# A change to a kernel

A Trainium2 kernel in raw Bass. Each change is traced through the code before it is run; then its result is given, and at the end why.

## The inputs

From the reference program:

~~~python
kernel_name = 'mk_vit_tower_d1_tok_img768_r4_baa32f'
~~~

The reference program's inputs, by name, type and shape:

~~~text
x: float32 [128, 3, 64, 64]
L0_tok_W: float32 [192, 768]
L0_tok_b: float32 [192]
L0_attn_W_attn: float32 [192, 576]
L0_attn_b_attn: float32 [576]
L0_attn_W_proj: float32 [192, 192]
L0_attn_b_proj: float32 [192]
L0_ffn_norm_scale: float32 [192]
L0_ffn_gate_w: float32 [16, 192]
L0_ffn_gate_b: float32 [16]
L0_ffn_mlp1_w: float32 [16, 768, 192]
L0_ffn_mlp1_b: float32 [16, 768]
L0_ffn_mlp2_w: float32 [16, 192, 384]
L0_ffn_mlp2_b: float32 [16, 192]
~~~

## The kernel

This version passes the check below. Parts that the changes do not touch are left out, as marked.

~~~python
import math
from contextlib import ExitStack
import numpy as np
import concourse.bass as bass
from concourse import mybir
ALU = mybir.AluOpType
ACT = mybir.ActivationFunctionType
AX_X = mybir.AxisListType.X
F32 = mybir.dt.float32
BF16 = mybir.dt.bfloat16
I32 = mybir.dt.int32
U32 = mybir.dt.uint32
P = 128
# ... lines 14 to 17 left out
DIM = 192
# ... lines 19 to 28 left out
LIMIT, ALPHA = 7.0, 1.702
# ... lines 30 to 52 left out
GLU_B, LIN_B = 3 * INNER, 3 * INNER + ICH
# ... lines 54 to 81 left out
    put("grow", REGION)
    put("tile", FINAL - 1 - p[:, None])
    put("next", FINAL - p[:, None])
    put("past", -P * (FINAL - 1 - p[:, None]))
    put("row", P - p[:, None])
    put("pad", TOKENS + p[:, None])
    put("before", p[:, None] < p[None, :])
    put("token", p[:, None] + P * np.arange(TILES)[None, :])
    put("tie", (EXPERTS - 1 - np.arange(EXPERTS)[None, :]) / EXPERTS)
    put("owed", ADDS_FROM + 16 * ((p[:, None] + EARLY) // ADDS))
    put("tile_e", EARLY - 1 - p[:, None])
    put("next_e", EARLY - p[:, None])
    put("spot_e", P * (EARLY - 1 - p[:, None]) + P)
    put("heads", p[:, None] + REGION * np.arange(ADDS)[None, :])
    put("owed_e", ADDS_FROM + 16 * (p[:, None] // ADDS))
    return c
def build(nc, x, consts, w_tok, b_tok, w_qkv, b_qkv, w_proj, nscale, w_gate, b_gate,
          w1, b1, w2, b2, out):
    routed = nc.dram_tensor("routed_rows", (SPARE + P, ROW), F32, kind="Internal").ap()
    with ExitStack() as ctx:
        def sb(name, shape, dt=F32):
            return ctx.enter_context(nc.sbuf_tensor(name, shape, dt))
        def bank(name):
            return ctx.enter_context(nc.psum_tensor(name, [P, 512], F32))
        def sem(name):
            return ctx.enter_context(nc.semaphore(name))
        banks = [bank(f"bank{i}") for i in range(8)]
        cst = sb("cst", [P, C_N])
        def const(name, rows=P):
            a, b = C_COLS[name]
            return cst[0:rows, a:b]
        ident = const("ident")
        w1_sb = sb("w1_sb", [P, EXPERTS, W1_N])
        w2_sb = sb("w2_sb", [P, EXPERTS, ICH, DIM])
        wtok_sb = sb("wtok_sb", [P, PCH, DIM])
        wqkv_all = sb("wqkv_sb", [P, 1160])
        wqkv_sb = wqkv_all[0:HALF + 1, 0:6 * DIM].rearrange("p (c f) -> p c f", c=2)
        wproj_sb = sb("wproj_sb", [P, YCH, DIM])
        wgate_sb = sb("wgate_sb", [HALF + 1, 2, EXPERTS])
        b2_sb = sb("b2_sb", [EXPERTS, DIM])
        b1_sb = sb("b1_sb", [2 * ICH * EXPERTS, P])
        btok_bc = sb("btok_bc", [P, DIM])
        nscale_bc, normed = sb("nscale_bc", [P, DIM]), sb("normed", [P, DIM])
        spare_w = sb("spare_w", [P, 1])
        ones_bf = sb("ones_bf", [P, P], BF16)
        before_bf = sb("before_bf", [P, P], BF16)
        token_i, head_i = sb("token_i", [P, TILES], I32), sb("head_i", [P, ADDS], I32)
        zero_row = sb("zero_row", [P, ROW])
        h0 = sb("h0", [P, TILES, DIM])
        base = h0
# ... lines 132 to 137 stand in the diff
        rope_c, rope_s = sb("rope_c", [P, 2 * DIM]), sb("rope_s", [P, 2 * DIM])
        qk = sb("qk", [P, 2 * DIM])
        qT = sb("qT", [HALF, 2, P])
        k_spread_all = sb("k_spread", [P, 2, IMGS, HH * SEQ])
        k_spread = k_spread_all[0:HALF].rearrange("p c i (h k) -> p c (i h k)", h=HH).rearrange(
            "p c (j h i k) -> p c j h i k", j=PAIRS, h=HH, i=2)
        half_s, sc1, sc2, prob = (sb(n, [P, HEADS, SEQ]) for n in ("half_s", "sc1", "sc2", "prob"))
        rmax, rsum, rinv = (sb(n, [P, HEADS]) for n in ("rmax", "rsum", "rinv"))
        rinv_own = sb("rinv_own", [P, 2, HEADS])
        p_pair = sb("p_pair", [P, HEADS, 2, SEQ])
        pT = sb("pT", [P, HEADS, GROUP])
        p_spread = sb("p_spread", [P, HEADS, P])
        yT = sb("yT", [P, YCH, P])
        h1 = sb("h1", [P, DIM])
        stats2, mv2 = sb("stats2", [P, 6]), sb("mv2", [P, 2])
        eps2, power2, ve2, roots = (sb(n, [P, 2]) for n in ("eps2", "power2", "ve2", "roots"))
        gain, shift = sb("gain", [P, 1]), sb("shift", [P, 2])
        packet = [sb(f"packet{i}", [P, ROW]) for i in range(PACKETS)]
        tT = sb("tT", [HALF + 1, 2, P])
        top_v, top_i = sb("top_v", [P, 8]), sb("top_i", [P, 8], U32)
        top_d, top_e, top_w = sb("top_d", [P, TOPK]), sb("top_e", [P, TOPK]), sb("top_w", [P, TOPK])
        esum, einv = sb("esum", [P, 1]), sb("einv", [P, 1])
        onehot = sb("onehot", [P, TOPK, EXPERTS])
        onehot_w = sb("onehot_w", [P, TOPK, EXPERTS])
        onehot_r = sb("onehot_r", [P, TOPK, EXPERTS])
        combT = sb("combT", [EXPERTS, P])
        chosen = sb("chosen", [P, EXPERTS], BF16)
        chosen_before = sb("chosen_before", [P, EXPERTS], BF16)
        place = sb("place", [P, EXPERTS])
        row_i = [sb(f"row_i{i}", [P, TOPK], I32) for i in range(PACKETS)]
        cnt = sb("cnt", [P, EXPERTS])
        cnt_i, cnt_i2 = sb("cnt_i", [P, EXPERTS], I32), sb("cnt_i2", [P, EXPERTS], I32)
        ntile, tend = sb("ntile", [P, EXPERTS]), sb("tend", [P, EXPERTS])
        passed = sb("passed", [P, EXPERTS])
        of_tile = sb("of_tile", [P, 11])
        ends_at = sb("ends_at", [P, EXPERTS])
        key, first, begun, mine = (sb(n, [P, EXPERTS]) for n in ("key", "first", "begun", "mine"))
        inside, at_row, at_mine = (sb(n, [P, EXPERTS]) for n in ("inside", "at_row", "at_mine"))
        left, lefts, numbers = (sb(n, [P, EXPERTS]) for n in ("left", "lefts", "numbers"))
        above, above_n = (a[:, 0:EXPERTS * EXPERTS].rearrange("p (e f) -> p e f", e=EXPERTS) for a in (rope_c, rope_s))
        pad_to = sb("pad_to", [P, SLOTS], I32)
        table_i = sb("table_i", [1, 4, SLOTS], I32)
        ones_f = sb("ones_f", [P, EXPERTS])
        full_i, full_i2 = sb("full_i", [P, EXPERTS], I32), sb("full_i2", [P, EXPERTS], I32)
        full, fend, fjump = sb("full", [P, EXPERTS]), sb("fend", [P, EXPERTS]), sb("fjump", [P, EXPERTS])
        fpassed, fends_at, fjumped = (sb(n, [P, EXPERTS]) for n in ("fpassed", "fends_at", "fjumped"))
        of_early = sb("of_early", [P, 8])
        capped, taken = sb("capped", [P, EXPERTS + 1]), sb("taken", [P, EXPERTS + 1])
        NX = 16
        NY = 8
        rows = [wtok_sb[:].rearrange("p c d -> p (c d)")[:, ROW * i:ROW * (i + 1)] for i in range(5)]
        rows += [x_sb[i][:, 4:6, :].rearrange("p c t -> p (c t)")[:, 0:ROW] for i in range(2)]
        rows += [wproj_sb[:].rearrange("p c d -> p (c d)")[:, ROW * i:ROW * (i + 1)] for i in range(2)]
        rows += [pT[:].rearrange("p h q -> p (h q)")[:, 0:ROW], p_pair[:].rearrange("p h i k -> p (h i k)")[:, 0:ROW]]
        rows += [a[:, 0:ROW] for a in (rope_c, rope_s, qk)]
        rows += [k_spread_all[:, i].rearrange("p i a -> p (i a)")[:, INNER:INNER + ROW] for i in range(2)]
        rT = [sb(f"rT{i}", [P, 2, P]) for i in range(2)]
        w1_now = [sb(f"w1_now{i}", [P, W1_N]) for i in range(2)] + [wqkv_all[:, 0:W1_N]]
        row_w = sb("row_w", [P, NX])
        row_to = sb("row_to", [P, NY], I32)
        gate_act = [k_spread_all[:, b].rearrange("p i a -> p (i a)")[:, 0:INNER] for b in range(2)]
        lin = [v_sb[:, b, 0:INNER] for b in range(2)]
        act_sb = [p_spread[:, ICH * b:ICH * (b + 1), :] for b in range(4)]
        y_out = [x_sb[b // 2][:, 2 * (b % 2):2 * (b % 2) + 2, :].rearrange("p c t -> p (c t)")[:, 0:DIM]
                 for b in range(4)]
        y_out += [a[:].rearrange("p h k -> p (h k)") for a in (half_s, sc1, sc2, prob)]
        ps_e, ps_b = banks[0][:, 0:DIM], banks[0][:, 256:256 + DIM]
        ps_qk = banks[1][:, 0:2 * DIM]
        def turned(b, a, rows=HALF):
            return banks[b][0:rows, a:a + 2 * P].rearrange("p (c t) -> p c t", c=2)
        ps_yT = banks[2][:, 0:YCH * P].rearrange("p (c t) -> p c t", c=YCH)
        ps_r, ps_cnt = banks[2][:, 384:384 + EXPERTS], banks[2][:, 416:416 + EXPERTS]
        ps_qT, ps_g = turned(3, 0), banks[3][:, 256:256 + EXPERTS]
        ps_kT = turned(4, 0)
        ps_v, ps_p = banks[5][:, 0:DIM], banks[5][:, 256:256 + DIM]
        ps_xT, ps_tT = turned(6, 0), turned(6, 256)
        ps_s, ps_cT = banks[7][:, 0:HEADS * GROUP], banks[7][0:EXPERTS, 384:384 + P]
        ps_b_late, ps_r_late, ps_cnt_late = banks[6][:, 0:DIM], banks[5][:, 0:EXPERTS], banks[5][:, 32:32 + EXPERTS]
        ps_full, ps_etab = banks[2][:, 432:432 + EXPERTS], banks[4][0:1, 256:256 + 4 * EARLY]
        ps_r_drain, ps_cT_drain = banks[1][:, 0:EXPERTS], banks[6][0:EXPERTS, 0:P]
        ps_tab, ps_valid = banks[7][0:1, 0:4 * FINAL], banks[7][:, 384:384 + FINAL]
        ps_b1 = banks[4][:, 0:2 * ICH * EXPERTS]
        ps_glu, ps_lin = [banks[0], banks[1]], [banks[2], banks[3]]
        ps_rT, ps_rT_early = [turned(4, 0, P), turned(5, 0, P)], [turned(b, a, P) for b in (4, 2) for a in (0, 256)]
        ps_yo = [banks[6][:, 0:DIM], banks[7][:, 0:DIM]]
        consts_in, wtok_in, wqkv_in, wsmall_in = sem("consts_in"), sem("wtok_in"), sem("wqkv_in"), sem("wsmall_in")
        btok_in = sem("btok_in")
        x_in = [sem("x_in0"), sem("x_in1")]
# ... lines 226 to 232 stand in the diff
                 "ve2_ready roots_ready base_ready gain_ready shift_ready normed_ready t_row_ready t_turned "
                 "tT_ready gated top_v_ready top_i_ready top_d_ready top_e_ready einv_ready top_w_ready "
                 "onehot_ready onehot_w_ready comb_ready token_ready chosen_ready ranked comb_turned "
                 "combT_ready b2_done base_full place_ready onehot_r_ready row_i_ready "
                 "chosen_before_ready").split()
        s = {n: sem(n) for n in names}
        scattered = [sem(f"scattered{i}") for i in range(PACKETS)]
        early_counted, early_step, early_turned, early_ready = (
            sem(n) for n in ("early_counted", "early_step", "early_turned", "early_ready"))
        counted, table_step, table_turned, pad_to_ready, table_ready, heads_out = (
            sem(n) for n in ("counted", "table_step", "table_turned", "pad_to_ready", "table_ready", "heads_out"))
        rows_in = [sem(f"rows_in{i}") for i in range(NX)]
        r_names = ("rows_turned rT_ready w1_ready noted first_done gate_ready lin_ready clip_ready act_ready "
                   "experts_done row_to_ready y_out_ready").split()
        r = {n: sem("r_" + n) for n in r_names}
        added = [sem(f"r_added{i}") for i in range(ADDS)]
        def wait(eng, semaphore, count):
            if not (isinstance(count, int) and count <= 0):
                eng.wait_ge(semaphore, count)
        def rows_out(t, buf):
            return (t - buf) * 16 * TOPK // PACKETS
        def alone(eng):
            eng.nop(nofuse=True)
        def unrolled(stages, tiles, step):
            for n in range(tiles + stages - 1):
                step(lambda k: n - k if 0 <= n - k < tiles else None,
                     lambda k, back=0: min(max(n - back - k + 1, 0), tiles), n)
        def bias_of(t):
            return ps_b_late if t >= TILES - 3 else ps_b
        def ranks_of(t):
            return ps_r_late if t >= TILES - 2 else ps_r_drain if t >= TILES - 5 else ps_r
        def turned_weights_of(t):
            return ps_cT_drain if TILES - 5 <= t < TILES - 3 else ps_cT
        def pipeline(eng, stages, tiles, step, unroll, looped=None, begin=0):
            first = -(-stages // unroll) * unroll
            last = first + ((looped or tiles) - first) // unroll * unroll
            def written_out(n):
                step(lambda k: n - k if 0 <= n - k < tiles else None,
                     lambda k, back=0: min(max(n - back - k + 1, 0), tiles), n)
            for n in range(begin, first):
                written_out(n)
            with eng.Fori(first, last - unroll + 1, unroll) as n0:
                for u in range(unroll):
                    step(lambda k: n0 + (u - k), lambda k, back=0: n0 + (u - k + 1 - back), u)
            for n in range(last, tiles + stages - 1):
                written_out(n)
        def owed_to(j, buf):
            if isinstance(j, int):
                return ADDS_FROM + 16 * (j // ADDS + 1) if j >= 0 else 0
            return (j - buf % ADDS) * (16 // ADDS) + (ADDS_FROM + 16)
# ... lines 283 to 288 left out
        def slots_of(pair, n):
            if pair is None:
# ... lines 291 to 295 left out
        def _(sp):
# ... lines 297 to 309 left out
            def load_x(t, buf):
                wait(sp, s["embedded"], t - 1)
# ... lines 312 to 349 left out
            sp.wait_ge(s["embedded"], TILES)
# ... lines 351 to 373 left out
        def _(pe):
# ... lines 375 to 378 left out
            def embed(t, buf, loads):
# ... lines 380 to 382 left out
                last.then_inc(s["embedded"], 1)
# ... lines 384 to 399 left out
            def qk_product(t):
                pe.wait_ge(s["xnT_ready"], t + 1)
# ... lines 402 to 507 left out
            def drain_turn(t):
                bank_free(("tT_ready", t), ("xnT_ready", TILES), ("combT_ready", min(t - 1, TILES - 3)))
# ... lines 510 to 513 left out
            def drain_bias(t):
                bank_free(("base_full", t), ("h0_ready", TILES))
# ... lines 516 to 564 left out
            def step(tile, seen, n):
# ... lines 566 to 568 left out
                if 1 < n < FILLING:
                    bank_free(("h0_ready", n))
                    embed(n, par, 16 * (n // 2 + 1))
                if tile(1) is not None:
                    bank_free(("xnT_ready", seen(1, 1)), ("tT_ready", seen(5, 1)))
                    turn_halves(tile(1), ps_xT, xn, "xn_ready", "xn_turned")
                if tile(2) is not None:
# ... lines 576 to 579 left out
                if tile(5) is not None:
                    bank_free(("tT_ready", seen(5, 1)), ("xnT_ready", seen(1)))
# ... lines 582 to 587 left out
                if tile(1) is not None:
                    bank_free(("rope_s_ready", seen(1, 1)))
                    qk_product(tile(1))
                if tile(6) is not None:
# ... lines 592 to 600 left out
                if tile(4) is not None:
                    bank_free(("h1_ready", seen(4, 1)), ("v_ready", seen(1, 1)))
                    project(tile(4))
                if tile(0) is not None and n >= FILLING:
                    t = tile(0)
                    bank_free(("h0_ready", seen(0, 1)), ("base_full", seen(6, 1)))
                    embed(t, par, 16 * (t // 2 + 1))
                if n == 0:
                    embed(0, 0, 16)
                    bank_free(("h0_ready", 1))
# ... lines 611 to 618 left out
                if tile(5) is not None:
                    bank_free(("top_i_ready", seen(5, 1)), ("qT_ready", seen(2)))
                    gate(tile(5))
                if tile(2) is not None:
                    bank_free(("sc1_ready", seen(2, 1)), ("combT_ready", seen(6)))
                    scores(tile(2))
                if tile(6) is not None:
                    bank_free(("base_full", seen(6, 1)), ("h0_ready", seen(0)))
# ... lines 627 to 633 left out
                if tile(1) is not None:
                    bank_free(("v_ready", seen(1, 1)), ("h1_ready", seen(4)))
                    v_product(tile(1))
                if tile(3) is not None:
# ... lines 638 to 679 left out
        def _(act):
# ... lines 681 to 689 left out
            def spread_keys(t):
                act.wait_ge(s["k_turned"], t + 1)
                wait(act, s["scores_done"], t)
                for h in range(HH):
                    last = nc.scalar.activation(
                        k_spread[:, :, :, h], ps_kT.rearrange("p c (j i k) -> p c j i k", j=PAIRS, i=2),
                        ACT.Copy, scale=const("head", HALF)[:, h:h + 1])
# ... lines 697 to 704 left out
            def gate(j, buf):
# ... lines 706 to 708 left out
                for c in range(ICH):
                    a = c * P
                    last = nc.scalar.activation(gate_act[b][:, a:a + P], ps_glu[b][:, a:a + P], ACT.Silu,
                                                bias=weights_of(j, buf)[:, GLU_B + c:GLU_B + c + 1], scale=ALPHA)
# ... lines 713 to 723 left out
            def note_weight(j, buf, expert):
                wait(act, r["y_out_ready"], j - NX + 1)
                nc.scalar.activation(row_w[:, buf:buf + 1], rows[buf][:, bass.ds(expert + W_AT, 1)], ACT.Copy,
                                     scale=1.0 / ALPHA).then_inc(r["noted"], 1)
# ... lines 728 to 734 left out
            def step(tile, seen, n):
                if tile(3) is not None:
# ... lines 737 to 741 left out
                if tile(1) is not None:
                    move(tile(1), xnT[0:HALF], ps_xT, "xn_turned", "v_done", "xnT_ready")
                if tile(2) is not None:
# ... lines 745 to 750 left out
                def turn_t():
                    if tile(5) is not None:
# ... lines 753 to 755 left out
                def turn_comb():
                    if tile(6) is not None:
                        move(tile(6), combT[:], turned_weights_of(tile(6)), "comb_turned", "b2_done", "combT_ready")
                if n <= TILES:
                    turn_t()
                    if tile(4) is not None:
                        turn_y(tile(4))
                    if tile(2) is not None:
                        spread_keys(tile(2))
                    turn_comb()
                    if tile(3) is not None:
                        spread_probs(tile(3))
                elif n == TILES + 1:
                    turn_y(last - 2)
                    turn_t()
                    spread_keys(last)
                    spread_probs(last - 1)
                    turn_comb()
                elif n == TILES + 2:
                    turn_y(last - 1)
                    turn_t()
                    spread_probs(last)
                    turn_y(last)
                    turn_comb()
                else:
                    turn_t()
                    turn_comb()
                    if n == TILES + 4:
                        act.wait_ge(s["proj_done"], TILES)
                        turned_early(1)
                        early[2] = expert_of(2)
                        copy_w1(2, 2, early[2])
                if tile(4) is not None:
                    t = tile(4)
                    act.wait_ge(s["shift_ready"], t + 1)
                    act.wait_ge(s["gain_ready"], t + 1)
                    wait(act, s["t_row_ready"], t)
                    nc.scalar.activation(normed[:], h1[:], ACT.Identity, bias=shift[:, 0:1], scale=roots[:, 0:1]
                                         ).then_inc(s["normed_ready"], 1)
                    nc.scalar.activation(h0[:, t, :], h1[:], ACT.Identity, bias=shift[:, 1:2], scale=gain[:]
                                         ).then_inc(s["base_ready"], 1)
                if n == TILES + 2:
                    act.wait_ge(early_ready, 1)
                    act.wait_ge(setup_dve, 5)
                    act.wait_ge(experts_in, 16 * LOADS_E * EXPERTS)
                    for j in range(2):
                        early[j] = expert_of(j)
                        copy_w1(j, j, early[j])
                if tile(5) is not None:
                    t = tile(5)
# ... lines 806 to 811 stand in the diff
                    nc.scalar.activation(spare_w[:], spare_w[:], ACT.Silu)
                    for j in range(3, EARLY):
                        early[j] = expert_of(j)
            unrolled(STAGES, TILES, step)
            gate(0, 0)
            copy_w1(3, 3, early[3])
            gate(1, 1)
            copy_w1(4, 4, early[4])
            gate(2, 2)
            copy_w1(5, 5, early[5])
            turned_early(2)
            gate(3, 3)
            for j in range(EARLY):
                note_weight(j, j, early[j])
            gate(4, 4)
            gate(5, 5)
            act.wait_ge(table_ready, 1)
            new = [(j, j) for j in (EARLY, EARLY + 1)]
            experts = [expert_of(j) for j, buf in new]
            for at, e in zip(new, experts):
                copy_w1(*at, e)
            for at in new:
                turned_rows(*at)
            for at, e in zip(new, experts):
                note_weight(*at, e)
            def r_step(pair, seen, n):
                new, old = slots_of(pair(0), n), slots_of(pair(1), n - 1)
                experts = [act.value_load(table_i[0:1, 0, bass.ds(j, 1)], min_val=0, max_val=EXPERTS - 1)
                           for j, buf in new]
                for at in old[0:1]:
                    gate(*at)
                for at, e in list(zip(new, experts))[0:1 if old else 2]:
                    copy_w1(*at, e)
                for at in new:
                    turned_rows(*at)
                for at in old[1:2]:
                    gate(*at)
                if old:
                    for at, e in list(zip(new, experts))[1:2]:
                        copy_w1(*at, e)
                for at, e in zip(new, experts):
                    note_weight(*at, e)
            pipeline(act, R_STAGES, R_PAIRS, r_step, NX // 2, SLOTS // 2, EARLY_PAIRS + 1)
        @block.vector
        def _(dve):
            V = nc.vector
            V.memset(chosen_before[:], 0.0).then_inc(s["chosen_before_ready"], 1)
            dve.wait_ge(setup_pool, 3)
            dve.wait_ge(consts_in, 16)
            V.tensor_copy(before_bf[:], const("before")).then_inc(setup_dve, 1)
            V.tensor_copy(head_i[:], const("heads"))
            V.tensor_copy(token_i[:], const("token")).then_inc(setup_dve, 1)
            pke = [P, TOPK, EXPERTS]
            phk = [P, HEADS, SEQ]
            def h0_of(t):
                return h0[:, bass.ds(t, 1), :].rearrange("p a d -> p (a d)")
            def scale_norm():
                dve.wait_ge(wsmall_in, 16 * 6)
                V.tensor_scalar(nscale_bc[:], nscale_bc[:], T_SCALE, None, ALU.mult).then_inc(setup_dve, 1)
                dve.wait_ge(setup_dve, 3)
            def embed_add(t):
                dve.wait_ge(s["embedded"], t + 1)
                if t == 0:
                    dve.wait_ge(btok_in, 16)
                V.tensor_tensor(h0_of(t), ps_e, btok_bc[:], ALU.add).then_inc(s["h0_ready"], 1)
            def embed_stats(t):
                dve.wait_ge(s["h0_ready"], t + 1)
# ... lines 879 to 892 stand in the diff
                cos = const("cos").unsqueeze(1).to_broadcast([P, 2 * HEADS, HD])
                sin = const("sin").rearrange("p (f u) -> p f u", u=2).unsqueeze(1).to_broadcast(
                    [P, 2 * HEADS, HD // 2, 2])
                V.tensor_tensor(rope_c[:].rearrange("p (h d) -> p h d", d=HD),
                                ps_qk.rearrange("p (h d) -> p h d", d=HD), cos, ALU.mult
                                ).then_inc(s["rope_c_ready"], 1)
                V.tensor_tensor(rope_s[:].rearrange("p (h f u) -> p h f u", h=2 * HEADS, u=2),
                                view[:, :, :, ::-1], sin, ALU.mult).then_inc(s["rope_s_ready"], 1)
            def rope_add(t):
                dve.wait_ge(s["rope_s_ready"], t + 1)
                wait(dve, s["k_turned"], t)
                V.tensor_tensor(qk[:], rope_c[:], rope_s[:], ALU.add).then_inc(s["qk_ready"], 1)
            def score_first(t):
                dve.wait_ge(s["scores_done"], t + 1)
                of_pair = ps_s.rearrange("p (h i k) -> p h i k", h=HEADS, i=2)
                V.scalar_tensor_tensor(half_s[:], of_pair[:, :, 0], const("own")[:, 0:1],
                                       const("causal").unsqueeze(1).to_broadcast(phk), ALU.mult, ALU.add
                                       ).then_inc(s["half_s_ready"], 1)
            def score_second(t):
                of_pair = ps_s.rearrange("p (h i k) -> p h i k", h=HEADS, i=2)
                dve.wait_ge(s["half_s_ready"], t + 1)
                V.scalar_tensor_tensor(sc1[:], of_pair[:, :, 1], const("own")[:, 1:2], half_s[:], ALU.mult, ALU.add
                                       ).then_inc(s["sc1_ready"], 1)
            def score_max(t):
                dve.wait_ge(s["sc1_ready"], t + 1)
                V.tensor_reduce(rmax[:], sc1[:], AX_X, ALU.max).then_inc(s["rmax_ready"], 1)
            def score_minus_max(t):
                dve.wait_ge(s["rmax_ready"], t + 1)
                wait(dve, s["prob_ready"], t)
                V.tensor_tensor(sc2[:], sc1[:], rmax[:].unsqueeze(2).to_broadcast(phk), ALU.subtract
                                ).then_inc(s["sc2_ready"], 1)
            def prob_sum(t):
                dve.wait_ge(s["prob_ready"], t + 1)
                V.tensor_reduce(rsum[:], prob[:], AX_X, ALU.add).then_inc(s["rsum_ready"], 1)
            def prob_inverse(t):
                dve.wait_ge(s["rsum_ready"], t + 1)
                V.reciprocal(rinv[:], rsum[:]).then_inc(s["rinv_done"], 1)
            def prob_inverse_own(t):
                dve.wait_ge(s["rinv_done"], t + 1)
                wait(dve, s["p_pair_ready"], 2 * t)
                V.tensor_tensor(rinv_own[:], rinv[:].unsqueeze(1).to_broadcast([P, 2, HEADS]),
                                const("odd").unsqueeze(2).to_broadcast([P, 2, HEADS]), ALU.mult
                                ).then_inc(s["rinv_ready"], 1)
            def normalise(t):
                dve.wait_ge(s["rinv_ready"], t + 1)
                for i in range(2):
                    V.tensor_tensor(p_pair[:, :, i], prob[:], rinv_own[:, i].unsqueeze(2).to_broadcast(phk), ALU.mult
                                    ).then_inc(s["p_pair_ready"], 1)
            def turn_probs(t):
                dve.wait_ge(s["p_pair_ready"], 2 * (t + 1))
# ... lines 943 to 945 left out
            def attn_add(t):
# ... lines 947 to 949 left out
                V.tensor_tensor(h1[:], ps_p, h0_of(t), ALU.add).then_inc(s["h1_ready"], 1)
# ... lines 951 to 958 left out
            def norm2(t):
                dve.wait_ge(s["normed_ready"], t + 1)
                wait(dve, scattered[t % PACKETS], rows_out(t, t % PACKETS))
                V.tensor_tensor(packet[t % PACKETS][:, 0:DIM], normed[:], nscale_bc[:], ALU.mult
# ... lines 963 to 967 left out
            def top_index(t):
# ... lines 969 to 972 left out
                V.tensor_scalar(top_d[:], top_v[:, 0:TOPK], top_v[:, 0:1], None, ALU.subtract
# ... lines 974 to 987 left out
            def top_weights(t):
                dve.wait_ge(s["einv_ready"], t + 1)
                V.tensor_scalar(top_w[:], top_e[:], einv[:], None, ALU.mult).then_inc(s["top_w_ready"], 1)
            def weigh_experts(t):
                dve.wait_ge(s["top_w_ready"], t + 1)
                V.tensor_tensor(onehot_w[:], onehot[:], top_w[:].unsqueeze(2).to_broadcast(pke), ALU.mult
# ... lines 994 to 1008 left out
            def place_chosen(t):
                dve.wait_ge(s["place_ready"], t + 1)
                V.tensor_tensor(onehot_r[:], onehot[:], place[:].unsqueeze(1).to_broadcast(pke), ALU.mult
# ... lines 1012 to 1034 left out
            def product(j, buf):
# ... lines 1036 to 1039 left out
                V.scalar_tensor_tensor(act_sb[buf % 4].rearrange("p c t -> p (c t)"), gate_act[b], SILU_LIMIT, lin[b],
                                       ALU.min, ALU.mult).then_inc(r["act_ready"], 1)
            def weigh(j, buf):
# ... lines 1043 to 1048 left out
                V.tensor_scalar(y_out[buf % NY], ps_yo[buf % 2], row_w[:, buf:buf + 1], None, ALU.mult
# ... lines 1050 to 1057 left out
            def early_counts():
# ... lines 1059 to 1064 left out
                etab(3, V.tensor_tensor_scan, fend[:], ones_f[:], full[:], 0.0, ALU.mult, ALU.add)
                etab(3, V.tensor_scalar, fjump[:], full[:], -float(P), float(REGION), ALU.mult, ALU.add)
                etab(4, V.tensor_scalar, fpassed[:], fend[:], const("tile_e"), None, ALU.is_le)
                etab(4, V.tensor_scalar, fends_at[:], fend[:], const("next_e"), None, ALU.is_equal)
                etab(4, V.tensor_scalar, capped[:, 1:EXPERTS + 1], fend[:], float(EARLY), float(P), ALU.min, ALU.mult)
                assert early_made[0] == EARLY_SOON
            def early_table():
                etab(6, V.tensor_tensor, fjumped[:], fpassed[:], fjump[:], ALU.mult)
                etab(6, V.tensor_reduce, e_column[4], fpassed[:], AX_X, ALU.add)
                etab(7, V.tensor_reduce, e_column[7], fends_at[:], AX_X, ALU.max)
                etab(8, V.tensor_tensor, taken[:, 0:EXPERTS], capped[:, 1:EXPERTS + 1], capped[:, 0:EXPERTS], ALU.subtract)
                etab(9, V.tensor_reduce, e_column[5], fjumped[:], AX_X, ALU.add)
                etab(10, V.tensor_scalar, e_column[0], e_column[4], float(EXPERTS - 1), None, ALU.min)
                etab(11, V.scalar_tensor_tensor, e_column[2], e_column[7], 16.0, const("owed_e"), ALU.mult, ALU.add)
# ... lines 1079 to 1085 left out
            def first_biases():
# ... lines 1087 to 1089 left out
                V.tensor_scalar(w1_sb[:, :, GLU_B:GLU_B + ICH], b1_now[:, :, 0], ALPHA, None, ALU.mult).then_inc(setup_dve, 1)
                V.tensor_scalar(w1_sb[:, :, LIN_B:LIN_B + ICH], b1_now[:, :, 1], 1.0, None, ALU.add).then_inc(setup_dve, 1)
            def step(tile, seen, n):
                def at(stage, work, *buf):
                    if tile(stage) is not None:
                        work(tile(stage), *buf)
                if n < FILLING:
                    at(0, embed_add)
                    at(0, embed_stats)
                    at(0, embed_aggr)
                at(6, mark_experts)
                at(6, choose_experts)
                at(3, prob_sum)
                at(6, top_weights)
                at(3, prob_inverse)
                at(3, prob_inverse_own)
                at(6, weigh_experts)
                if n >= TILES:
                    at(3, normalise)
                at(6, combine)
                at(6, note_token)
                at(1, rope_products)
                at(3, turn_probs)
                if n == TILES + 1:
                    early_counts()
                if n > TILES + 1:
                    at(6, place_all)
                    at(6, place_chosen)
                    at(6, place_sum)
                if n == TILES + 2:
                    early_table()
                if n < TILES + 3:
                    at(4, attn_add)
                    at(4, attn_stats)
                    if n < TILES + 2:
                        at(6, place_all)
                    at(4, attn_aggr)
                at(1, rope_add)
                if n < TILES + 2:
                    at(6, place_chosen)
                    at(6, place_sum)
                if n == TILES + 2:
                    early_done()
                    first_biases()
                    at(4, norm2)
                    attn_add(TILES - 1)
                    attn_stats(TILES - 1)
                    attn_aggr(TILES - 1)
                if n >= FILLING:
                    at(0, embed_add)
                    at(0, embed_stats)
                at(5, top_max)
                if n >= FILLING:
                    at(0, embed_aggr)
                at(5, top_index)
                at(2, score_first)
                at(2, score_second)
# ... lines 1147 to 1153 stand in the diff
                if n < TILES + STAGES - 2:
                    at(6, add_bias)
            unrolled(STAGES, TILES, step)
            made = [0]
            def tab(needs, op, *args):
                if needs:
                    dve.wait_ge(table_step, needs)
                op(*args).then_inc(table_step, 1)
                made[0] += 1
            column = [of_tile[:, i:i + 1] for i in range(11)]
            pee = [P, EXPERTS, EXPERTS]
            linear(0, 0)
            dve.wait_ge(counted, 1)
            tab(0, V.scalar_tensor_tensor, cnt_i[:], ps_cnt_late, float(P - 1), taken[:, 0:EXPERTS], ALU.add, ALU.subtract)
            tab(0, V.tensor_tensor, cnt[:, 0:EXPERTS], ps_cnt_late, taken[:, 0:EXPERTS], ALU.subtract)
            tab(1, V.tensor_scalar, cnt_i2[:], cnt_i[:], P.bit_length() - 1, None, ALU.logical_shift_right)
            tab(2, V.tensor_tensor, key[:], cnt[:, 0:EXPERTS], const("tie"), ALU.add)
            tab(3, V.tensor_copy, ntile[:], cnt_i2[:])
            tab(4, V.tensor_tensor, above, key[:].unsqueeze(1).to_broadcast(pee), key[:].unsqueeze(2).to_broadcast(pee), ALU.is_ge)
            tab(6, V.tensor_tensor, above_n, above, ntile[:].unsqueeze(1).to_broadcast(pee), ALU.mult)
            tab(7, V.tensor_reduce, tend[:], above_n, AX_X, ALU.add)
            tab(8, V.tensor_tensor, first[:], tend[:], ntile[:], ALU.subtract)
            tab(8, V.tensor_scalar, passed[:], tend[:], const("tile"), None, ALU.is_le)
            tab(8, V.tensor_scalar, ends_at[:], tend[:], const("next"), None, ALU.is_equal)
            tab(9, V.tensor_scalar, begun[:], first[:], const("tile"), None, ALU.is_le)
            tab(9, V.tensor_scalar, inside[:], first[:], -float(P), const("past"), ALU.mult, ALU.subtract)
            tab(12, V.tensor_tensor, mine[:], begun[:], passed[:], ALU.subtract)
            tab(13, V.scalar_tensor_tensor, at_row[:], inside[:], -float(P), const("region"), ALU.add, ALU.add)
            tab(13, V.tensor_tensor, left[:], cnt[:, 0:EXPERTS], inside[:], ALU.subtract)
            linear(1, 1)
            product(0, 0)
            tab(15, V.tensor_tensor, at_row[:], at_row[:], taken[:, 0:EXPERTS], ALU.add)
            tab(17, V.tensor_tensor, at_mine[:], at_row[:], mine[:], ALU.mult)
            tab(17, V.tensor_tensor, lefts[:], left[:], mine[:], ALU.mult)
            tab(17, V.tensor_tensor, numbers[:], const("expert"), mine[:], ALU.mult)
            tab(11, V.tensor_reduce, column[7], ends_at[:], AX_X, ALU.max)
            tab(14, V.tensor_reduce, column[5], mine[:], AX_X, ALU.add)
            tab(18, V.tensor_reduce, column[4], at_mine[:], AX_X, ALU.add)
            tab(19, V.tensor_reduce, column[3], lefts[:], AX_X, ALU.add)
            tab(20, V.tensor_reduce, column[0], numbers[:], AX_X, ALU.add)
            tab(22, V.scalar_tensor_tensor, column[9], column[5], 0.5, column[7], ALU.is_lt, ALU.max)
            tab(24, V.scalar_tensor_tensor, column[1], column[3], float(P), column[4], ALU.min, ALU.add)
            tab(26, V.scalar_tensor_tensor, column[2], column[9], 16.0, const("owed"), ALU.mult, ALU.add)
            tab(28, V.tensor_scalar, column[10], column[2], -16.0, None, ALU.add)
            assert made[0] == TABLE_STEPS
            add_bias(TILES - 1)
            product(1, 1)
            dve.wait_ge(table_turned, 1)
            V.tensor_copy(table_i[:, :, EARLY:SLOTS], ps_tab.rearrange("p (a j) -> p a j", a=4)).then_inc(table_ready, 1)
            V.tensor_scalar(pad_to[:, EARLY:SLOTS], ps_valid, const("row"), const("pad"), ALU.is_lt, ALU.mult
# ... lines 1204 to 1214 left out
            for j in range(2, EARLY):
                weigh(j, j)
            dve.wait_ge(table_ready, 1)
            dve.wait_ge(pad_to_ready, 1)
            def r_step(pair, seen, n):
                for at in slots_of(pair(1), n - 1):
                    linear(*at)
                    product(*at)
                for at in [] if isinstance(pair(2), int) and pair(2) < EARLY_PAIRS else slots_of(pair(2), n - 2):
                    weigh(*at)
            pipeline(dve, R_STAGES, R_PAIRS, r_step, NX // 2, SLOTS // 2, EARLY_PAIRS + 1)
        @block.gpsimd
        def _(pool):
            G = nc.gpsimd
            G.memset(ones_bf[:], 1.0).then_inc(setup_pool, 1)
            G.memset(zero_row[:], 0.0).then_inc(setup_pool, 1)
            G.memset(capped[:, 0:1], 0.0)
            G.memset(taken[:, EXPERTS:EXPERTS + 1], 0.0)
            for buf in packet:
                G.memset(buf[:], 0.0)
            G.memset(p_spread[:], 0.0)
            G.memset(v_sb[:, :, DIM + 1:V_N], 0.0)
            G.memset(v_sb[:, :, DIM:DIM + 1], 1.0)
            G.memset(spare_w[:], 0.0)
            G.memset(eps2[:, 0:1], T_EPS)
            G.memset(eps2[:, 1:2], EPS)
            G.memset(power2[:], -0.5)
            G.memset(ones_f[:], 1.0).then_inc(setup_pool, 1)
            pool.wait_ge(setup_pool, 3)
            def scatter(t, k0, k1):
                buf = t % PACKETS
                pool.wait_ge(s["row_i_ready"], t + 1)
                pool.wait_ge(s["comb_ready"], t + 1)
                pool.wait_ge(s["token_ready"], t + 1)
                alone(pool)
                for k in range(k0, k1):
                    G.indirect_dma_start(out=routed, out_offset=bass.IndirectOffsetOnAxis(
                        ap=row_i[t % PACKETS][:, k:k + 1].bitcast(U32), axis=0),
                        in_=packet[buf][:], in_offset=None).then_inc(scattered[buf], 16)
            def clear_head(i):
                pool.wait_ge(setup_dve, 3)
                alone(pool)
                G.indirect_dma_start(out=routed, out_offset=bass.IndirectOffsetOnAxis(
                    ap=head_i[:, i:i + 1].bitcast(U32), axis=0),
                    in_=zero_row[:], in_offset=None).then_inc(added[i], 16)
            def embed_root(t):
                pool.wait_ge(s["mv1_ready"], t + 1)
                alone(pool)
                G.tensor_scalar(ve1[:], mv1[:, 1:2], 1.0, EPS, ALU.mult, ALU.add).then_inc(s["ve1_ready"], 1)
# ... lines 1264 to 1269 stand in the diff
                G.tensor_tensor(ve2[:], mv2[:, 1:2].to_broadcast([P, 2]), eps2[:], ALU.add).then_inc(s["ve2_ready"], 1)
                pool.wait_ge(s["ve2_ready"], t + 1)
                wait(pool, s["normed_ready"], t)
                wait(pool, s["base_ready"], t)
                G.tensor_tensor(roots[:], ve2[:], power2[:], ALU.pow).then_inc(s["roots_ready"], 1)
                pool.wait_ge(s["roots_ready"], t + 1)
                G.tensor_scalar(gain[:], roots[:, 1:2], 1.0, None, ALU.add).then_inc(s["gain_ready"], 1)
                G.tensor_scalar(shift[:], roots[:], mv2[:, 0:1], -1.0, ALU.mult, ALU.mult).then_inc(s["shift_ready"], 1)
            def normalise(t):
                pool.wait_ge(s["rinv_ready"], t + 1)
                wait(pool, s["pT_ready"], t)
                for i in range(2):
                    G.tensor_tensor(p_pair[:, :, i], prob[:], rinv_own[:, i].unsqueeze(2).to_broadcast(
                        [P, HEADS, SEQ]), ALU.mult).then_inc(s["p_pair_ready"], 1)
            def step(tile, seen, n):
                late, now = n - STAGES, n - STAGES + 1
                drained = n > TILES + 2
                if tile(3) is not None and n < TILES:
                    normalise(tile(3))
                if 0 <= late and not drained:
                    scatter(late, 2, TOPK)
                if tile(4) is not None:
                    attn_roots(tile(4))
                if tile(0) is not None:
                    embed_root(tile(0))
                if 2 <= n < 2 + ADDS:
                    clear_head(n - 2)
                if 0 <= now and not drained:
                    pool.wait_ge(s["pv_done"], tile(3) + 1)
                    scatter(now, 0, 2)
                if n == TILES + 3:
                    scatter(late, 2, TOPK)
                if drained:
                    scatter(now, 0, TOPK)
            unrolled(STAGES, TILES, step)
            pool.wait_ge(base_out, 16 * TILES)
            pool.wait_ge(dump_out, 16)
            pool.wait_ge(table_ready, 1)
            def r_step(tile, seen, n):
                if tile(2) is not None:
                    j, b = tile(2), (n - 2) % NX
                    known = isinstance(j, int)
                    if not (known and j == EARLY):
                        if b % ADDS > 0:
                            owed = pool.value_load(table_i[0:1, 2, bass.ds(j, 1)], min_val=ADDS_FROM, max_val=16 * SLOTS)
                        if b % ADDS < ADDS - 1 and not (known and j < ADDS):
                            owed_wrap = pool.value_load(table_i[0:1, 3, bass.ds(j, 1)], min_val=ADDS_FROM, max_val=16 * SLOTS)
                        alone(pool)
                    pool.wait_ge(r["row_to_ready"], j + 1)
# ... lines 1319 to 1328 left out
                    G.indirect_dma_start(out=out, out_offset=bass.IndirectOffsetOnAxis(
# ... lines 1330 to 1375 left out
~~~

## The check

Each version is built for the chip and then run in the instruction-level simulator with its race detector on. The run must end, and the outputs must be finite and agree with the reference within bounds. A version can fail by a data race, a semaphore race, a deadlock, NaN or inf, wrong values, a read of memory that it has not written, or a refusal by the build. The simulator fills memory that was never written with NaN and refuses most reads of bytes that still belong to an earlier tile.

## Change 1, to the kernel above

~~~diff
--- before.py
+++ after.py
@@ -132,6 +132,7 @@
         v_sb = sb("v_sb", [P, 2, 2 * DIM])
         x_sb = [sb(f"x_sb{i}", [P, PCH, P]) for i in range(2)]
         stats1, mv1, ve1, rstd1 = sb("stats1", [P, 6]), sb("mv1", [P, 2]), sb("ve1", [P, 1]), sb("rstd1", [P, 1])
+        shift1 = sb("shift1", [P, 1])
         xn = sb("xn", [P, DIM])
         xnT_all = sb("xnT", [P, 2, P])
         xnT = xnT_all[0:HALF + 1]
@@ -226,7 +227,7 @@
         experts_in, base_out, dump_out = sem("experts_in"), sem("base_out"), sem("dump_out")
         b1_turned = sem("b1_turned")
         setup_pool, setup_dve, setup_act = sem("setup_pool"), sem("setup_dve"), sem("setup_act")
-        names = ("embedded h0_ready stats1_ready mv1_ready ve1_ready rstd1_ready xn_ready xn_turned xnT_ready "
+        names = ("embedded h0_ready stats1_ready mv1_ready ve1_ready rstd1_ready shift1_ready xn_ready xn_turned xnT_ready "
                  "qk_done v_done rope_c_ready rope_s_ready qk_ready v_ready q_turned k_turned qT_ready k_spread_ready scores_done "
                  "half_s_ready sc1_ready rmax_ready sc2_ready prob_ready rsum_ready rinv_done rinv_ready p_pair_ready pT_ready "
                  "p_spread_ready pv_done yT_ready proj_done h1_ready stats2_ready mv2_ready "
@@ -806,6 +807,13 @@
                     act.wait_ge(s["top_d_ready"], t + 1)
                     wait(act, s["top_w_ready"], t)
                     nc.scalar.activation(top_e[:], top_d[:], ACT.Exp, accum_out=esum[:]).then_inc(s["top_e_ready"], 1)
+                if tile(0) is not None:
+                    t = tile(0)
+                    act.wait_ge(s["rstd1_ready"], t + 1)
+                    act.wait_ge(s["shift1_ready"], t + 1)
+                    wait(act, s["xn_turned"], t)
+                    nc.scalar.activation(xn[:], h0[:, t, :], ACT.Identity, bias=shift1[:], scale=rstd1[:]
+                                         ).then_inc(s["xn_ready"], 1)
                 if n == TILES + 3:
                     turned_early(0)
                 if n == TILES + 4:
@@ -879,14 +887,10 @@
                 alone(dve)
                 V.bn_stats(stats1[:], h0_of(t)).then_inc(s["stats1_ready"], 1)
             def embed_aggr(t):
+                wait(dve, s["xn_ready"], t)
                 dve.wait_ge(s["stats1_ready"], t + 1)
                 alone(dve)
                 V.bn_aggr(mv1[:], stats1[:]).then_inc(s["mv1_ready"], 1)
-            def norm(t):
-                dve.wait_ge(s["rstd1_ready"], t + 1)
-                wait(dve, s["xn_turned"], t)
-                V.tensor_scalar(xn[:], h0_of(t), mv1[:, 0:1], rstd1[:], ALU.subtract, ALU.mult
-                                ).then_inc(s["xn_ready"], 1)
             def rope_products(t):
                 dve.wait_ge(s["qk_done"], t + 1)
                 view = ps_qk.rearrange("p (h f u) -> p h f u", h=2 * HEADS, u=2)
@@ -1147,7 +1151,6 @@
                 at(2, score_max)
                 if n != TILES + 2:
                     at(4, norm2)
-                at(0, norm)
                 at(2, score_minus_max)
                 if n == 1:
                     scale_norm()
@@ -1264,6 +1267,8 @@
                 pool.wait_ge(s["ve1_ready"], t + 1)
                 wait(pool, s["xn_ready"], t)
                 G.tensor_tensor(rstd1[:], ve1[:], power2[:, 0:1], ALU.pow).then_inc(s["rstd1_ready"], 1)
+                pool.wait_ge(s["rstd1_ready"], t + 1)
+                G.tensor_scalar(shift1[:], rstd1[:], mv1[:, 0:1], -1.0, ALU.mult, ALU.mult).then_inc(s["shift1_ready"], 1)
             def attn_roots(t):
                 pool.wait_ge(s["mv2_ready"], t + 1)
                 alone(pool)
~~~

### Trace

1. The diff in order.
   - Hunk 1 adds SBUF tensor `shift1` [P, 1], fp32.
   - Hunk 2 adds semaphore `shift1_ready`.
   - Hunk 3 adds, at the end of an ACT step for `tile(0)`, waits on `rstd1_ready`, `shift1_ready` and `xn_turned`, then an Identity activation `h0[:, t, :]` -> `xn`, incrementing `xn_ready`.
   - Hunk 4 adds `wait(dve, s["xn_ready"], t)` to `embed_aggr` and removes `norm` on DVE.
   - Hunk 5 removes the call of `norm`.
   - Hunk 6 adds on Pool a wait for `rstd1_ready` and a `tensor_scalar` giving `shift1`.

2. Space and names. `shift1` costs 4 bytes a partition before any padding. Counting `names` gives 67 old entries, now 68. The printed others (the arrays `x_in`, `scattered`, `rows_in` and `added`, 12 in `r_names`, 22 singles) leave the total at 128, against the 256 on the core, of which some are reserved. Growth is small and closes here.

3. Operands. `shift1` is a Pool `tensor_scalar` with input `rstd1[:]`, scalar pointer `mv1[:, 0:1]` and immediate -1.0, all in SBUF. Per the Trainium skill's ScalarE page, ACTIVATE computes func(scale * in + bias) with per-partition pointers. `bias=shift1[:]` and `scale=rstd1[:]` are [P, 1] in SBUF. The result is rstd*x - rstd*mean, equal to the removed (x - mean)*rstd up to rounding. The order of Pool's operations is (rstd * mean) * -1, the right sign.

4. First writers. Tile 0: DVE adds into h0[0], `h0_ready`=1; stats gives `stats1_ready`=1; aggr gives `mv1_ready`=1 (its new wait has count 0, skipped). Pool writes ve1, waits `ve1_ready`>=1, writes rstd1, waits `rstd1_ready`>=1, writes shift1. ACT waits `rstd1_ready`>=1 and `shift1_ready`>=1, then reads h0[0]. It has no direct `h0_ready` wait. Is the DVE write ordered? `embed_stats` waits `h0_ready`, and the chain stats1, mv1, ve1, rstd1 carries that to ACT. Closed by `act.wait_ge(s["rstd1_ready"], t + 1)`.

5. Rewrites, middle tile t=5.
   - mv1: DVE waits `xn_ready`>=5 before aggr(5). xn(4) waited `shift1_ready`>=5, whose increment follows both Pool reads of mv1(4).
   - rstd1: Pool's `wait(pool, s["xn_ready"], t)` is 5, so ACT has read rstd1(4).
   - shift1: written after that wait on the same queue, so xn(4) has read it.
   - ve1: ve1(5) is written after Pool waited `rstd1_ready`>=5 in tile 4, so the power has read it.
   - xn: ACT waits `xn_turned`>=5, the same count that DVE used, so the PE transposes of tile 4 are done.

6. h0 in place. ACT overwrites h0[t] with the base at stage 4, four steps after reading h0[t] for xn. Between them lie PE, DVE and Pool work leading to `shift_ready`, which depends on the attention of tile t and so on xn(t). Ordered.

7. stats1, since `norm` used to make DVE wait for `rstd1_ready` between aggr(t) and stats(t+1). In the filling steps the sequence is now aggr(0), add(1), wait `h0_ready`>=2, stats(1). Can stats(1) overwrite what aggr(0) reads? add(1) sits between them on DVE and its completion is awaited by `dve.wait_ge(s["h0_ready"], t + 1)`. The Trainium skill's PSUM page calls VectorE's queue strict FIFO, and its VectorE page says the next op, if held, does not start until the pipe empties; its warning concerns a read after a write. Here an earlier read is followed by a completed later instruction and a wait on it. In later steps `rope_products` also waits `qk_done` of the preceding tile, which descends from its mv1. Ordered.

8. Other orders that the removed waits gave DVE. `rstd1_ready` also showed that Pool had passed `attn_roots` of stage 4, reading mv2. That is still shown by `norm2`, which waits `normed_ready`, for ACT waits `shift_ready` and `gain_ready` first. `xn_turned` showed PE progress through the previous step. The next `rope_products` regains that from `qk_done`. Ahead of it in the next step, top_w work touches DVE/ACT data, while rinv_own is guarded by `p_pair_ready`. The guards around `chosen` are left out, so nothing is claimed for them.

9. Orders lost by readers of `xn_ready`. PE's wait used to imply DVE's score_second and score_max of the same step. PE scores still carry `("sc1_ready", seen(2, 1))`, and the projection bank carries `h1_ready`. ACT rewrites `normed` only after `t_row_ready` and `top_e` after `top_w_ready`. These guards are explicit.

10. Deadlock, step n=0. ACT waits for Pool's shift1(0), Pool for mv1(0), DVE for `embedded`=1 from PE's `embed(0, 0, 16)`. No edge points back to ACT. Step 1: DVE aggr(1) waits `xn_ready`>=1, the end of ACT step 0; PE's turn of tile 0 waits on the same. Both lie one step forward.

11. Deadlock, steady step n=10. ACT's tail waits shift1(10). Pool reaches it after `normalise(7)`, `scatter` of an older tile, `attn_roots(6)` and `xn_ready`>=10, which is ACT's step 9. mv1(10) comes from DVE step 10 after `top_max`, needing `xn_ready`>=10 too. Could ACT's tail block something DVE needs before aggr(10)? prob, p_spread, yT and tT of step 10 come earlier in ACT's step, before `normed` and `top_e`. `top_e` already waited `top_d_ready`, which DVE gives just after aggr(10). ACT thus adds only a wait on work of equal age. PE's next need, turn of tile 10, is in step 11. Pool's `pv_done` wait comes after `embed_root` in the step. No cycle.

12. Last tile, n=TILES-1: xn(TILES-1) is issued before ACT enters step TILES, where `move(tile(1), ...)` needs its transpose. `xn_ready` ends at TILES and `shift1_ready` at TILES. No later step enters `tile(0)`. Both are incremented by a single engine, so no wait can be met by a foreign increment.

13. Weighing. No fault follows from the printed lines. The riskiest access is aggr(t+1) writing mv1 while Pool's new shift1(t) reads column 0; `wait(dve, s["xn_ready"], t)` closes it through shift1_ready. Second is the stats1 rewrite of step 7, closed by the `h0_ready` wait on FIFO DVE. The forecast is a pass, with some doubt left by transitive orders in unprinted lines.

Verdict before the run: it passes the check (chance of passing: 87 in 100).

### Result

The version passed the check. It also gave the right result on a Trainium2 chip.

## Why change 1 passed

A near version failed with a data race:

~~~text
RaceCondition: Single-core race (core 0)
WRITE(mv1) without proper synchronization with prior op READ(mv1) which is Pool instruction #22, but this WRITE is only synchronized with Pool instructions through #20.
Prior Instruction I-10105 :  PL TensorScalarPtr out=[dt.float32@ve1_set:[[1, 128], [1, 1]]] in=[dt.float32@mv1_set+1:[[2, 128], [1, 1]], 1, 0.00001] op0=AluOpType.mult reverse0=False op1=AluOpType.add reverse1=False apply_transpose=False is_tensor_scalar_addr=False is_scalar_tensor_tensor=False is_tensor_tensor_scan=False negate_second_output=False  update:S[ve1_ready]++1
[cut]
~~~

From that version to this one:

~~~diff
--- before.py
+++ after.py
@@ -888,4 +888,5 @@
                 V.bn_stats(stats1[:], h0_of(t)).then_inc(s["stats1_ready"], 1)
             def embed_aggr(t):
+                wait(dve, s["xn_ready"], t)
                 dve.wait_ge(s["stats1_ready"], t + 1)
                 alone(dve)
~~~

The change deletes `norm`, and with it DVE's `dve.wait_ge(s["rstd1_ready"], t + 1)`. In the passing kernel that wait ran before the next tile's `bn_aggr`. It proved that Pool had read `mv1` for `ve1`, since Pool waits for `ve1_ready` before the power that increments `rstd1_ready`. `mv1` is a single buffer, and the change adds a second Pool reader, `shift1`.

The new first line of `embed_aggr`, `wait(dve, s["xn_ready"], t)`, restores the order. ACT increments `xn_ready` for the preceding tile only after waiting on `shift1_ready`. That increment follows both Pool reads on a chain of completed waits.

The near version lacks only this line. Its message names a `WRITE(mv1)` against Pool instruction I-10105, which reads `mv1_set+1` and updates `ve1_ready`. That is the old column-1 read, and the write was synchronised only through Pool #20 while the read is #22. The later column-0 read by `shift1` would be just as open; the message does not name it. The deciding rule comes from the code and the message: a rewrite of a buffer that another engine reads must be ordered, here by a wait, after every earlier reader's completion.

The trace in hindsight. The forecast was right. Step 5 decided it: for `mv1` it followed `xn_ready` back through `shift1_ready` to both Pool reads. The recount of `names` gives 67 before and 68 after, as step 2 has it. Step 13 named the `shift1` read as riskiest; the near run reported the `ve1` read of the same buffer, closed by the same line. The result settles the doubt about transitive orders in unprinted lines, for the checker's run and for the correct chip output. Step 8 left the guards around `chosen` open because their lines are left out, and the pass closes that for the run made.

To carry over. When an operation moves to another engine, list which single-buffer rewrites relied on the waits that leave with it, and check that the replacement wait follows every reader of the buffer, old and new.
